# A change to a kernel

A Trainium2 kernel in raw Bass. Each change is traced through the code before it is run; then its result is given, and at the end why.

## The inputs

The reference program's inputs, by name, type and shape:

~~~text
x: float32 [128, 32, 256]
ctx_768: float32 [128, 257, 192]
L0_xattn_Wq: float32 [256, 512]
L0_xattn_Wk: float32 [192, 512]
L0_xattn_Wv: float32 [192, 512]
L0_xattn_Wo: float32 [512, 256]
L0_xattn_bo: float32 [256]
L0_attn_ln_g: float32 [256]
L0_attn_ln_b: float32 [256]
L0_attn_Wx: float32 [256, 256]
L0_attn_Ww: float32 [256, 256]
L0_attn_bw: float32 [256]
L0_attn_Wk: float32 [256, 256]
L0_attn_Wv: float32 [256, 256]
L0_attn_Wr: float32 [256, 256]
L0_attn_Wo: float32 [256, 256]
L0_ffn_U1: float32 [256, 64]
L0_ffn_V1: float32 [64, 1024]
L0_ffn_b1: float32 [1024]
L0_ffn_U2: float32 [1024, 64]
L0_ffn_V2: float32 [64, 256]
L0_ffn_b2: float32 [256]
~~~

## The kernel

This version passes the check below. Parts that the changes do not touch are left out, as marked.

~~~python
from contextlib import ExitStack
import concourse.bass as bass
import concourse.mybir as mybir
import numpy as np
F32 = mybir.dt.float32
F32R = mybir.dt.float32r
U8 = mybir.dt.uint8
ACT = mybir.ActivationFunctionType
ALU = mybir.AluOpType
AX = mybir.AxisListType
B, S, D = 128, 32, 256
L, C = 257, 192
H, DH = 8, 64
INNER = H * DH
F, R = 1024, 64
G = 8
NG = B // G
T = G * S
P = 128
LP = L + 1
LT = 2
SCALE = DH ** -0.5
EPS = 1e-5
A_MIN = 2.0 ** -25
BLK = 8
NB = S // BLK
RING = 3
BANKS = 4
PREP, HERE, POST, FFN, END = 1, 0, -1, -2, -3
FILL1 = [["Sq", "Qf", "WV"], ["O2"], [], ["Qa0"], [], ["Qa1", "H0"], ["Qb"], ["Sp", "H2"]]
FILL2 = [[], ["Y3", "Y1", "XT"], ["q0", "q2", "Y2", "XT2"], ["z", "q1", "XT3"], ["q3", "k", "Pf"], ["r"], ["v"],
         ["TP"]]
NEXT, OLD, OLDER = NG - 1, NG - 2, NG - 3
ENDING = {(NG, 0): [("Sq", OLD), ("WV", NEXT), ("Qf", OLDER)], (NG, 1): [("O2", OLD), ("Y3", OLDER), ("Y1", NEXT)],
          (NG, 2): [("Y2", OLD), ("XT2", NEXT)], (NG, 3): [("z", NEXT)], (NG, 4): [("k", NEXT), ("XT3", OLD)],
          (NG, 5): [("r", NEXT), ("Pf", OLD)], (NG, 6): [("v", NEXT), ("H0", OLD)],
          (NG, 7): [("H2", OLD), ("Qf", OLD), ("Sp", NEXT)],
          (NG + 1, 0): [("Sq", NEXT), ("Y3", OLD), ("O2", NEXT)], (NG + 1, 2): [("Y2", NEXT)],
          (NG + 1, 3): [("XT3", NEXT)], (NG + 1, 4): [("Pf", NEXT)], (NG + 1, 5): [("H0", NEXT)],
          (NG + 1, 7): [("H2", NEXT), ("Qf", NEXT), ("Y3", NEXT)]}
BEGINNING = {1: ["XT"], 2: ["q0", "q2", "q1", "q3"], 3: ["Qa0"], 5: ["Qa1"], 6: ["Qb"]}
BUSY = {("Y2", OLD): 4, ("XT2", NEXT): 5, ("H2", OLD): 2, ("Y3", OLD): 1, ("O2", NEXT): 3, ("Y2", NEXT): 9,
        ("XT3", NEXT): 1, ("Pf", NEXT): 1, ("H2", NEXT): 3, ("Qf", NEXT): 1}
TILES = {"WV": ["WV0", "WV1"]}
for pair in ("H0 H1", "H2 H3"):
    TILES[pair.split()[0]] = pair.split()
TILES.update({n: [n + "e", n + "o"] for n in ("Qa0", "Qa1", "Qb")})
TILES.update({"Sp": ["S0", "S1"], "Sq": ["S2", "S3"]})
SHIFT = {"XT": PREP, "TP": HERE}
# ... lines 50 to 54 left out
FIRST, LAST = -1, NG + 1
def fills(i, b):
# ... lines 57 to 61 left out
    for table in (FILL1, FILL2):
        part = [(n, i + SHIFT[n]) for n in table[b] if 0 <= i + SHIFT[n] < NG]
        parts.append(part)
    if i == 0 and b == 2:
        parts[0].append(("VT", 0))
    if i == 0 and b == 4:
        parts[1].append(("WZ", 0))
    return parts
def bank_table():
    table = {}
    for i in range(FIRST, LAST + 1):
        for b in range(G):
            for part in fills(i, b):
                for name, g in part:
                    for n in TILES.get(name, [name]):
                        k = len(table)
                        table[n, g] = (k % BANKS, k // BANKS + 1)
    return table
BANK = bank_table()
HATS = 9
DECAYS = 5
class Chain:
    def __init__(self, engine, sem):
        self.engine, self.sem, self.k = engine, sem, 0
    def sign(self, instruction):
        instruction.then_inc(self.sem, 1)
        self.k += 1
        return self.k
    def need(self, k):
        self.engine.wait_ge(self.sem, k)
    def link(self, instruction):
        self.need(self.sign(instruction))
def build(nc, a, out):
    with ExitStack() as ctx:
        def sb(name, shape, dt=F32):
            return ctx.enter_context(nc.sbuf_tensor(name, shape, dt))
        def ps(name, shape):
            return ctx.enter_context(nc.psum_tensor(name, shape, F32))
        def sem(name):
            return ctx.enter_context(nc.semaphore(name))
# ... lines 102 to 127 left out
        xin, xn0 = sb("xin", [P, 2, D]), sb("xn0", [P, 2, D])
# ... lines 129 to 138 left out
        at, kt, rt_, vt = (sb(n, [P, 2, T]) for n in ("at", "kt", "rt", "vt"))
        su, inv = sb("su", [P, 2 * T]), sb("inv", [P, 2 * T])
        tot, itot, pr = sb("tot", [P, T // 2]), sb("itot", [P, T // 4]), sb("pr", [P, T // 4, 4])
        wb, cf = sb("wb", [P, T // 16, NB]), sb("cf", [P, T // 16, 9])
        ke, rhat = sb("ke", [P, 2 * T]), sb("rhat", [P, 2 * T])
# ... lines 144 to 149 left out
        ob = sb("ob", [P, 2, D])
        wxt_raw, ww_raw, tail_t = hid[:, 0:2], hid[:, 2:4], hid[:, 4].rearrange("p (c b) -> p c b", c=2)
        vt_all = hid[:, 5:7].rearrange("p c t -> p (c t)")
        raw_w = qk[1][:].rearrange("p b s -> p (b s)")
        w2_raw, wo_raw, wo2_raw = raw_w[:, 0:1536], raw_w[:, 1536:2560], raw_w[:, 2560:3072]
        wq_raw = khat[:, 0:1024]
        mask_raw, bw_raw = hid[:, 7, 0:P], hid[:, 7, P:P + 2]
        scores = ps("scores", [P, 2, 512])
        ptp = ps("ptp", [P, LT, 256])
        acc = ps("acc", [P, 2, 256])
        gb = [ps(f"gb{i}", [P, 2, 256]) for i in range(BANKS)]
        wq_in, wk_in, id_in, small_in, wb_in, x_in, xb_in, vsp_in, vt_out, out_done = (
            sem(n) for n in ("wq_in", "wk_in", "id_in", "small_in", "wb_in", "x_in", "xb_in", "vsp_in", "vt_out",
                             "out_done"))
        ctxt_in = [sem(f"ctxt_in{i}") for i in range(RING)]
        ctxn_in = [sem(f"ctxn_in{i}") for i in range(RING)]
        bank_filled = [sem(f"bank_filled{i}") for i in range(BANKS)]
        bank_drained = [sem(f"bank_drained{i}") for i in range(BANKS)]
        names = ("half_ready zeros_ready small_ready scores_ready nmax_ready exp_ready probs_ready pt_ready ptev_ready "
                 "acc_ready pc_ready ptm_ready var0_ready var1_ready var2_ready rstd0_ready rstd1_ready rstd2_ready xn0_ready xn1_ready xn2_ready xb_ready ob_ready "
                 "wq_ready weights_ready wz_h_ready xt1_h_ready xt2_h_ready xt2_l_ready o_h_ready o2_h_ready tanh_ready dec_ready hat_ready dve_chain").split()
        s = {n: sem(n) for n in names}
        x_v = a["x"].rearrange("(g t p) d -> g p t d", g=NG, p=P)
        out_v = out.rearrange("(g t p) d -> g p t d", g=NG, p=P)
        ctxt_v, ctxn_v = a["ctx_t"], a["ctx_n"]
        scratch = nc.dram_tensor("tail_values", [B, INNER], F32, kind="Internal").ap()
        SMALL = [(mask_raw, a["mask"]), (bw_raw, a["bw"]), (head[:], a["head"]), (same[:], a["same"]),
                 (diag[:], a["diag"]), (vecs[:, 0:2], a["ln_g"]), (vecs[:, 2:4], a["ln_b"]),
                 (vecs[:, 6:14], a["b1"])]
        WEIGHTS = [(wv_w[:], a["wv"]), (tail_t, a["ctx_tail"]), (bo[:], a["bo"]), (wo_raw, a["wo"].rearrange("p c d -> p (c d)")),
                   (wxt_raw, a["wxt"]), (ww_raw, a["ww"]), (w2_raw[:, 0:512], a["wk2"].rearrange("p c d -> p (c d)")), (w2_raw[:, 512:1024], a["wv2"].rearrange("p c d -> p (c d)")),
                   (w2_raw[:, 1024:1536], a["wr2"].rearrange("p c d -> p (c d)")), (wo2_raw, a["wo2"].rearrange("p c d -> p (c d)")), (u1[:], a["u1"]), (v1[:], a["v1"]),
                   (u2[:], a["u2"]), (v2[:], a["v2"]), (b2[:], a["b2"])]
        W_S, W_B = 16 * len(SMALL), 16 * len(WEIGHTS)
        block = ctx.enter_context(nc.Block())
        @block.sync
        def _(sp):
            def load_t(n):
                if n >= RING:
                    sp.wait_ge(s["scores_ready"], 2 * (n - RING + 1))
                sp.dma_start(raw_t[n % RING][:], ctxt_v[n]).then_inc(ctxt_in[n % RING], 16)
            def load_n(n):
                if n >= RING:
                    sp.wait_ge(s["acc_ready"], 3 * (n - RING + 1))
                sp.dma_start(raw_n[n % RING][:], ctxn_v[n]).then_inc(ctxn_in[n % RING], 16)
            def load_x(g):
                if g > 0:
                    sp.wait_ge(s["xn0_ready"], g)
                sp.dma_start(xin[:], x_v[g]).then_inc(x_in, 16)
            def load_xb(g):
                if g > 0:
                    bank, k = BANK["Y1", g - 1]
                    sp.wait_ge(bank_drained[bank], k)
                sp.dma_start(xb[:], x_v[g]).then_inc(xb_in, 16)
            def load_tail_values(g):
                if g == 0:
                    sp.wait_ge(s["zeros_ready"], 1)
                    sp.wait_ge(vt_out, 16)
                else:
                    bank, k = BANK["WV1", g - 1]
                    sp.wait_ge(bank_filled[bank], k)
                for h in range(H):
                    cols = slice(h * DH, (h + 1) * DH)
                    for half in range(2):
                        sp.dma_start(vsp[half * 64 + h:half * 64 + 64:H, cols], scratch[g * G:(g + 1) * G, cols])\
                            .then_inc(vsp_in, 16)
            def store(g):
                bank, k = BANK["Y3", g]
                sp.wait_ge(bank_drained[bank], k)
                sp.dma_start(out_v[g], ob[:]).then_inc(out_done, 16)
            load_x(0)
            sp.dma_start(ident[:], a["ident"]).then_inc(id_in, 16)
# ... lines 222 to 226 left out
            for n in range(1, RING):
                load_t(n)
                load_n(n)
            load_x(2)
            for i in range(0, LAST + 2):
                for b in range(G):
                    n = i * G + b
                    if b == 2 and 0 <= i - 3 < NG:
                        store(i - 3)
                    if b == 2 and i < NG:
                        load_xb(i)
                    if b == 5 and i < NG:
                        load_tail_values(i)
                    if b == 7 and i + 3 < NG:
                        load_x(i + 3)
                    if n + RING < B:
                        load_t(n + RING)
                        load_n(n + RING)
            sp.wait_ge(out_done, 16 * NG)
        @block.tensor
        def _(pe):
            mm = nc.tensor.matmul
            def tile(name, g):
                bank, k = BANK[name, g]
                if k > 1:
                    pe.wait_ge(bank_drained[bank], k - 1)
                return gb[bank]
            def done(name, g, last):
                last.then_inc(bank_filled[BANK[name, g][0]], 1)
            def drained(name, g):
                bank, k = BANK[name, g]
                pe.wait_ge(bank_drained[bank], k)
            def terms(out_, factors):
                products = [(w, x) for (w_h, w_l), (x_h, x_l) in factors
                            for w, x in ((w_h, x_h), (w_l, x_h), (w_h, x_l))]
                for k, (w, x) in enumerate(products):
                    last = mm(out_, w, x, start=k == 0, stop=k == len(products) - 1)
                return last
            def turn(name, g):
                x_, ready = {"XT": (xn0, "xn0_ready"), "XT2": (xn1, "xn1_ready"), "XT3": (xn2, "xn2_ready")}[name]
                out_ = tile(name, g)
                pe.wait_ge(s[ready], g + 1)
                for t in range(2):
                    for c in range(2):
                        last = nc.tensor.transpose(out_[:, c, t * P:(t + 1) * P], x_[:, t, c * P:(c + 1) * P],
                                                   ident[:])
                done(name, g, last)
            def q(p, g):
                out_ = tile(f"q{p}", g)
                drained("XT", g)
                if g == 0 and p == 0:
                    pe.wait_ge(s["wq_ready"], 1)
                p_ = slice(p * P, (p + 1) * P)
                last = terms(out_[:, 0], [((wq_h[:, c, p_], wq_l[:, c, p_]), (xt1_h[:, c], xt1_l[:, c]))
                                          for c in range(2)])
                done(f"q{p}", g, last)
            def qk_wide(j, g):
                even, odd = tile(f"Qa{j}e", g), tile(f"Qa{j}o", g)
                drained(f"q{j}", g)
                drained(f"q{j + 2}", g)
                if g == 0 and j == 0:
                    pe.wait_ge(wk_in, 16)
                for k in range(2):
                    p = j + 2 * k
                    last_even = mm(even[:, k], wk[0:64, p, 0:P], qs[0:64, p], start=True, stop=True)
                    last_odd = mm(odd[:, k], wk[64:128, p, 0:P], qs[64:128, p], start=True, stop=True)
                done(f"Qa{j}e", g, last_even)
                done(f"Qa{j}o", g, last_odd)
            def qk_rest(g):
                even, odd = tile("Qbe", g), tile("Qbo", g)
                for j in range(2):
                    for k in range(2):
                        p, half = j + 2 * k, slice(64 * k, 64 * k + 64)
                        last_even = mm(even[half, j], wk[0:64, p, P:C], qs[0:64, p], start=True, stop=True)
                        last_odd = mm(odd[half, j], wk[64:128, p, P:C], qs[64:128, p], start=True, stop=True)
                done("Qbe", g, last_even)
                done("Qbo", g, last_odd)
            def score(n):
                g, b = n // G, n % G
                pe.wait_ge(ctxt_in[n % RING], 16 * (n // RING + 1))
                if b == 0:
                    drained("Qbo", g)
                if n > 0:
                    pe.wait_ge(s["exp_ready"], 2 * n)
                x, w = raw_t[n % RING], qk[g % 2]
                for r in range(2):
# ... lines 313 to 317 left out
            def turn_probs(n):
                pe.wait_ge(s["probs_ready"], n + 1)
                if n > 0:
                    pe.wait_ge(s["ptev_ready"], n)
                for r in range(2):
                    for t in range(LT):
                        last = nc.tensor.transpose(ptp[:, t, r * P:(r + 1) * P],
                                                   probs[n % 2][:, r, t * P:(t + 1) * P], ident[:])
                last.then_inc(s["pt_ready"], 1)
            def pv(n):
                pe.wait_ge(s["ptev_ready"], n + 1)
                pe.wait_ge(ctxn_in[n % RING], 16 * (n // RING + 1))
                if n > 0:
                    pe.wait_ge(s["pc_ready"], n)
                x = raw_n[n % RING]
                for t in range(LT):
# ... lines 334 to 340 left out
            def tail_values():
                out_ = tile("VT", 0)
                pe.wait_ge(wb_in, W_B)
                flat = out_[:].rearrange("p c t -> p (c t)")
                mm(flat, tail_t[:, 0], wv_w[:, 0].rearrange("p h d -> p (h d)"), start=True, stop=False)
                last = mm(flat, tail_t[0:64, 1], wv_w[0:64, 1].rearrange("p h d -> p (h d)"), start=False, stop=True)
                done("VT", 0, last)
            def wz_product():
                out_ = tile("WZ", 0)
                pe.wait_ge(wb_in, W_B)
                for i in range(2):
                    for j in range(2):
                        last = mm(out_[:, i], wxt_raw[:, j, i * P:(i + 1) * P], ww_raw[:, j], start=j == 0,
                                  stop=j == 1)
                done("WZ", 0, last)
            def turn_tails(g):
                out_ = tile("TP", g)
                pe.wait_ge(s["ptm_ready"], (g + 1) * G)
                for r in range(2):
                    last = mm(out_[:, 0, 0:S], ptm[g % 2][:, r].rearrange("p a b h -> p (a b h)"), diag[:],
                              start=r == 0, stop=r == 1)
                done("TP", g, last)
            def wv(g):
                out_ = [tile("WV0", g), tile("WV1", g)]
                pe.wait_ge(s["pc_ready"], (g + 1) * G)
                def head(h, w, x_, start=False, stop=False):
                    return mm(out_[h // 4][64 * (h % 2):64 * (h % 2) + 64, h % 4 // 2], w, x_, start=start, stop=stop)
# ... lines 368 to 370 left out
                drained("TP", g)
                pe.wait_ge(vsp_in, 256 * (g + 1))
                for i in range(2):
                    for h in pairs[i]:
# ... lines 375 to 382 left out
            def y1(g):
                out_ = tile("Y1", g)
                drained("WV1", g)
                if g == 0:
                    pe.wait_ge(s["weights_ready"], 1)
                for t in range(2):
                    t_ = slice(t * P, (t + 1) * P)
                    last = terms(out_[:, t], [((o_h[:, p, t_], o_l[:, p, t_]), (wo_h[:, p], wo_l[:, p]))
                                              for p in range(4)])
                done("Y1", g, last)
            def project(name, g):
                w_h, w_l = {"z": (wz_h, wz_l), "k": (w2_h[:, 0], w2_l[:, 0]), "r": (w2_h[:, 2], w2_l[:, 2])}[name]
                out_ = tile(name, g)
                if name == "z":
                    pe.wait_ge(s["xt2_l_ready"], g + 1)
                    if g == 0:
                        drained("WZ", 0)
                for o in range(2):
                    o_ = slice(o * P, (o + 1) * P)
                    last = terms(out_[:, o], [((w_h[:, c, o_], w_l[:, c, o_]), (xt2_h[:, c], xt2_l[:, c]))
                                              for c in range(2)])
                done(name, g, last)
            def v(g):
                out_ = tile("v", g)
                for t in range(2):
                    t_ = slice(t * P, (t + 1) * P)
                    last = terms(out_[:, t], [((xt2_h[:, c, t_], xt2_l[:, c, t_]), (w2_h[:, 1, c], w2_l[:, 1, c]))
                                              for c in range(2)])
                done("v", g, last)
            def s_tiles(c, g):
                even, odd = tile(f"S{2 * c}", g), tile(f"S{2 * c + 1}", g)
                pe.wait_ge(s["hat_ready"], HATS * (g + 1))
                for t in range(2):
                    t_ = slice(t * P, (t + 1) * P)
                    for i in range(NB):
                        keys = i * 2 * T + c * T + t * P
                        block = slice(i * BLK, (i + 1) * BLK)
                        for r0, out_ in ((0, even), (64, odd)):
                            last = mm(out_[:, 0, t_].rearrange("p (b i) -> p b i", i=S)[:, :, block],
                                      khat[r0:r0 + 64, keys:keys + P],
                                      rhat[r0:r0 + 64, c * T + t * P:c * T + (t + 1) * P]
                                      .rearrange("p (b i) -> p b i", i=S)[:, :, block], start=True, stop=True)
                            if (t, i) == (1, NB - 1):
                                done(f"S{2 * c + r0 // 64}", g, last)
            def o2_(g):
                out_ = tile("O2", g)
                drained("S3", g)
                drained("v", g)
                for j in range(8):
                    t, h = j // 4, j % 4
                    r0 = 64 * (h % 2)
                    last = mm(out_[r0:r0 + 64, h // 2, t * P:(t + 1) * P], vt[:, t, h * 64:(h + 1) * 64], s2[:, j],
                              start=True, stop=True)
                done("O2", g, last)
            def y2(g):
                out_ = tile("Y2", g)
                drained("O2", g)
                for t in range(2):
                    t_ = slice(t * P, (t + 1) * P)
                    last = terms(out_[:, t], [((o2_h[:, c, t_], o2_l[:, c, t_]), (wo2_h[:, c], wo2_l[:, c]))
                                              for c in range(2)])
                done("Y2", g, last)
            def pf_(g):
                out_ = tile("Pf", g)
                drained("XT3", g)
                for c in range(2):
                    last = mm(out_[:, 0], u1[:, c], xt3[:, c], start=c == 0, stop=c == 1)
                done("Pf", g, last)
            def hidden(i, g):
                even, odd = tile(f"H{i}", g), tile(f"H{i + 1}", g)
                drained("Pf", g)
                for c in range(2):
                    f = (2 * i + 2 * c) * P
                    last_even = mm(even[:, c], v1[0:64, f:f + P], pf[0:64], start=True, stop=True)
                    last_odd = mm(odd[:, c], v1[64:128, f + P:f + 2 * P], pf[64:128], start=True, stop=True)
                done(f"H{i}", g, last_even)
                done(f"H{i + 1}", g, last_odd)
            def qf_(g):
                out_ = tile("Qf", g)
                drained("H3", g)
                for c in range(8):
                    r0 = 64 * (c % 2)
                    last = mm(out_[r0:r0 + 64, 0], u2[:, c], hid[:, c], start=c < 2, stop=c > 5)
                done("Qf", g, last)
            def y3(g):
                out_ = tile("Y3", g)
                drained("Qf", g)
                for t in range(2):
                    last = mm(out_[:, t], qf[:, t * P:(t + 1) * P], v2[:], start=True, stop=True)
                done("Y3", g, last)
# ... lines 473 to 480 left out
            steps["Sp"], steps["Sq"] = lambda g: s_tiles(0, g), lambda g: s_tiles(1, g)
# ... lines 482 to 486 left out
            def stay_busy(count):
                pe.wait_ge(s["exp_ready"], 2 * B)
                for k in range(count):
                    mm(scores[:, 0, 0:256], ident[:], v1[:, 0:256], start=True, stop=True)
            pe.wait_ge(id_in, 16)
            for i in range(FIRST, LAST + 1):
                for b in range(G):
# ... lines 494 to 508 left out
        def _(act):
            go = nc.scalar.activation
            def wait_tile(name, g):
                bank, k = BANK[name, g]
                act.wait_ge(bank_filled[bank], k)
                return gb[bank]
            def drain(name, g, last):
                last.then_inc(bank_drained[BANK[name, g][0]], 1)
            def exps(n):
                act.wait_ge(s["nmax_ready"], n + 1)
                if n > 1:
                    act.wait_ge(s["ptm_ready"], n - 1)
                for r in range(2):
                    go(probs[n % 2][:, r, 0:L], scores[:, r, 0:L], ACT.Exp, bias=nmax[:, r:r + 1],
                       accum_out=rsum[:, r:r + 1]).then_inc(s["exp_ready"], 1)
            def pt_out(n):
                act.wait_ge(s["pt_ready"], n + 1)
                go(pt[:], ptp[:], ACT.Copy).then_inc(s["ptev_ready"], 1)
            def pc_out(n):
                act.wait_ge(s["acc_ready"], 3 * n + 3)
                b = n % G
                go(pc[:, :, b * S:(b + 1) * S],
                   acc[:].rearrange("p c (h s) -> p (c h) s", h=H)[:, 0:H + H // 2], ACT.Copy)\
                    .then_inc(s["pc_ready"], 1)
            def step(name, g):
                if name in ("Y1", "Y2", "Y3", "TP") or name[0] == "S":
                    return
                for n in TILES.get(name, [name]):
                    t = wait_tile(n, g)
                    if n == "XT":
                        go(xt1_h[:], t[:], ACT.Copy).then_inc(s["xt1_h_ready"], 1)
                    elif n == "XT2":
                        for c in range(2):
                            last = go(xt2[:, c], t[:, c], ACT.Identity, scale=vecs[:, c:c + 1],
                                      bias=vecs[:, 2 + c:3 + c])
                        drain(n, g, last)
                        bank, k = BANK["XT2", g]
                        act.wait_ge(bank_drained[bank], k)
                        go(xt2_h[:], xt2[:], ACT.Copy).then_inc(s["xt2_h_ready"], 1)
                    elif n == "XT3":
                        drain(n, g, go(xt3[:], t[:], ACT.Copy))
                    elif n[0] == "q":
                        drain(n, g, go(qs[:, int(n[1])], t[:, 0], ACT.Copy, scale=SCALE))
                    elif n[:2] in ("Qa", "Qb"):
                        of_batch = "p k (b s) -> p k b s"
                        if n[1] == "a":
                            h = 2 * int(n[2]) + (n[3] == "o")
                            to = qk[g % 2][:, :, 0:256].rearrange("p b (k h s) -> p k h b s", k=2, s=S)[:, :, h]
                        else:
                            to = qk[g % 2][:, :, 256:384].rearrange("p b (j o s) -> p o j b s", o=2, s=S)                                [:, int(n[2] == "o")]
                        drain(n, g, go(to, t[:].rearrange(of_batch, b=G), ACT.Copy))
                    elif n[:2] == "WV":
                        go(o_h[:, 2 * int(n[2]):2 * int(n[2]) + 2], t[:], ACT.Copy).then_inc(s["o_h_ready"], 1)
                    elif n == "VT":
                        drain(n, g, go(vt_all, t[:].rearrange("p c t -> p (c t)"), ACT.Copy))
                    elif n == "WZ":
                        go(wz_h[:], t[:], ACT.Copy).then_inc(s["wz_h_ready"], 1)
                    elif n == "z":
                        for c in range(2):
                            last = go(at[:, c], t[:, c], ACT.Tanh, scale=0.5, bias=vecs[:, 4 + c:5 + c])
                        last.then_inc(s["tanh_ready"], 1)
                        act.wait_ge(s["tanh_ready"], 2 * g + 1)
                        drain(n, g, go(at[:], at[:], ACT.Copy, scale=-0.5, bias=0.5))
                    elif n == "r":
                        go(rt_[:], t[:], ACT.Tanh, scale=0.5).then_inc(s["tanh_ready"], 1)
                        act.wait_ge(s["tanh_ready"], 2 * g + 2)
                        drain(n, g, go(rt_[:], rt_[:], ACT.Copy, scale=0.5, bias=0.5))
                    elif n == "k":
                        drain(n, g, go(kt[:], t[:], ACT.Copy))
                    elif n == "v":
                        drain(n, g, go(vt[:], t[:], ACT.Copy))
                    elif n == "O2":
                        go(o2_h[:], t[:], ACT.Copy).then_inc(s["o2_h_ready"], 1)
                    elif n == "Pf":
                        drain(n, g, go(pf[:], t[:, 0], ACT.Copy))
                    elif n[0] == "H":
                        i = int(n[1])
                        for c in range(2):
                            f = 4 * (i // 2) + 2 * c + i % 2
                            last = go(hid[:, f], t[:, c], ACT.Gelu_apprx_tanh, bias=vecs[:, 6 + f:7 + f])
                        drain(n, g, last)
                    elif n == "Qf":
                        drain(n, g, go(qf[:], t[:, 0], ACT.Copy))
            act.dma_start(wq_raw, a["wq"].rearrange("p c d -> p (c d)")).then_inc(wq_in, 16)
            for dst, src in SMALL:
                act.dma_start(dst, src).then_inc(small_in, 16)
            act.wait_ge(s["half_ready"], 1)
            go(warm[:], half[:], ACT.Exp)
            act.wait_ge(s["xn0_ready"], 1)
            act.dma_start(xin[:], x_v[1]).then_inc(x_in, 16)
            for i in range(FIRST, LAST + 1):
                for b in range(G):
                    n = i * G + b
                    before, behind = fills(i, b)
                    if i == 1 and b == 0:
                        act.wait_ge(s["small_ready"], 1)
                    if i == 0 and b == 3:
                        act.wait_ge(s["weights_ready"], 1)
                    if 0 <= n < B:
                        pt_out(n)
# ... lines 609 to 612 left out
                    if i == 0 and b == 3:
                        bank, k = BANK["VT", 0]
                        act.wait_ge(bank_drained[bank], k)
                        act.dma_start(scratch, vt_all).then_inc(vt_out, 16)
                    if 0 <= n < B:
                        pc_out(n)
# ... lines 619 to 621 left out
        def _(dve):
# ... lines 623 to 626 left out
            def wait_tile(name, g):
                bank, k = BANK[name, g]
                dve.wait_ge(bank_filled[bank], k)
                return gb[bank]
            def drain(name, g, last):
                last.then_inc(bank_drained[BANK[name, g][0]], 1)
            def drained(name, g):
                bank, k = BANK[name, g]
                dve.wait_ge(bank_drained[bank], k)
            def norm_stats(x, ln):
                for t in range(2):
                    last = v_.bn_stats(stats[:, ln, t], x[:, t])
                link(last)
                for t in range(2):
                    last = v_.bn_aggr(mv[:, ln, t], stats[:, ln, t])
                link(last)
                v_.tensor_scalar(ve[:, ln], mv[:, ln, :, 1], EPS * EPS / (1.0 + EPS) if ln == 1 else EPS, None,
                                 ALU.add).then_inc(s[f"var{ln}_ready"], 1)
            def norm_apply(x, ln, g, xn_):
                dve.wait_ge(s[f"rstd{ln}_ready"], g + 1)
                for t in range(2):
                    last = v_.tensor_scalar(xn_[:, t], x[:, t], mv[:, ln, t, 0:1], rstd[:, ln, t:t + 1],
                                            ALU.subtract, ALU.mult)
                last.then_inc(s[f"xn{ln}_ready"], 1)
            def nmaxs(n):
                dve.wait_ge(s["scores_ready"], 2 * n + 2)
                v_.tensor_reduce(nmax[:], scores[:, :, 0:L], AX.X, ALU.max, negate=True)\
                    .then_inc(s["nmax_ready"], 1)
            def norm_probs(n):
                dve.wait_ge(s["exp_ready"], 2 * n + 2)
                link(v_.reciprocal(rinv[:], rsum[:]))
                p_ = probs[n % 2]
                v_.tensor_tensor(p_[:, :, 0:L], p_[:, :, 0:L],
                                 rinv[:].rearrange("p (r o) -> p r o", o=1).to_broadcast([P, 2, L]),
                                 ALU.mult).then_inc(s["probs_ready"], 1)
            a4, su4, inv4 = (x.rearrange("p (n j) -> p n j", j=4)
                             for x in (at[:].rearrange("p c t -> p (c t)"), su[:], inv[:]))
            tot1 = tot[:].rearrange("p (n o) -> p n o", o=1)
            halves = tot[:].rearrange("p (m h) -> p m h", h=2)
            firsts = tot[:].rearrange("p (n q h) -> p n q h", q=NB, h=2)[:, :, :, 0]
            def decay(g, k, instruction):
                instruction.then_inc(s["dec_ready"], 1)
            def decayed(g, k):
                dve.wait_ge(s["dec_ready"], DECAYS * g + k)
            def step(n, g):
                if n == "ln0":
                    dve.wait_ge(x_in, 16 * (g + 1))
                    norm_stats(xin, 0)
                elif n == "xn0":
                    if g > 0:
                        bank, k = BANK["XT", g - 1]
                        dve.wait_ge(bank_filled[bank], k)
                    norm_apply(xin, 0, g, xn0)
                elif n == "xn1":
                    norm_apply(x12[g % 2], 1, g, xn1)
                elif n == "xn2":
                    norm_apply(x12[g % 2], 2, g, xn2)
                elif n == "XT":
                    t = wait_tile(n, g)
                    dve.wait_ge(s["xt1_h_ready"], g + 1)
                    drain(n, g, v_.tensor_tensor(xt1_l[:], t[:], xt1_h[:].bitcast(F32), ALU.subtract))
                elif n == "XT2":
                    dve.wait_ge(s["xt2_h_ready"], g + 1)
                    v_.tensor_tensor(xt2_l[:], xt2[:], xt2_h[:].bitcast(F32), ALU.subtract)\
                        .then_inc(s["xt2_l_ready"], 1)
                elif n[:2] == "WV":
                    j = int(n[2])
                    t = wait_tile(n, g)
                    dve.wait_ge(s["o_h_ready"], 2 * g + j + 1)
                    j_ = slice(2 * j, 2 * j + 2)
                    drain(n, g, v_.tensor_tensor(o_l[:, j_], t[:], o_h[:, j_].bitcast(F32), ALU.subtract))
                elif n == "O2":
                    t = wait_tile(n, g)
                    dve.wait_ge(s["o2_h_ready"], g + 1)
                    drain(n, g, v_.tensor_tensor(o2_l[:], t[:], o2_h[:].bitcast(F32), ALU.subtract))
                elif n == "WZ":
                    t = wait_tile(n, g)
                    dve.wait_ge(s["wz_h_ready"], 1)
                    drain(n, g, v_.tensor_tensor(wz_l[:], t[:], wz_h[:].bitcast(F32), ALU.subtract))
                elif n == "psp":
# ... lines 707 to 731 left out
                elif n == "su":
                    drained("z", g)
                    link(v_.tensor_scalar(su4[:, :, 2:3], a4[:, :, 3:4], A_MIN, None, ALU.max))
                    link(v_.scalar_tensor_tensor(su4[:, :, 1:2], a4[:, :, 2:3], A_MIN, su4[:, :, 2:3], ALU.max,
                                                 ALU.mult))
                    decay(g, 1, v_.scalar_tensor_tensor(su4[:, :, 0:1], a4[:, :, 1:2], A_MIN, su4[:, :, 1:2],
                                                        ALU.max, ALU.mult))
                    decayed(g, 1)
                    decay(g, 2, v_.scalar_tensor_tensor(tot1, a4[:, :, 0:1], A_MIN, su4[:, :, 0:1], ALU.max,
                                                        ALU.mult))
                elif n[0] == "i":
                    j = int(n[1])
                    marks[n] = sign(v_.reciprocal(inv4[:, :, j:j + 1], su4[:, :, j:j + 1]))
                elif n == "ti":
                    decayed(g, 2)
                    decay(g, 3, v_.reciprocal(itot[:].rearrange("p (m o) -> p m o", o=1), halves[:, :, 1:2]))
                elif n == "pr":
                    need(marks["i2"])
                    decay(g, 4, v_.tensor_tensor(pr[:], inv[:].rearrange("p (m h j) -> p m h j", h=2, j=4)[:, :, 1],
                                                 halves[:, :, 1:2].to_broadcast([P, T // 4, 4]), ALU.mult))
                elif n == "cf":
                    v_.tensor_copy(cf[:, :, 0:9:4], firsts[:, :, 1:NB])
                    link(v_.tensor_tensor(wb[:].rearrange("p n (q o) -> p (n q) o", o=1), halves[:, :, 0:1],
                                          halves[:, :, 1:2], ALU.mult))
                    link(v_.tensor_tensor(cf[:, :, 3:8:4], wb[:, :, 1:3], firsts[:, :, 2:4], ALU.mult))
                    decay(g, 5, v_.tensor_tensor(cf[:, :, 6:7], wb[:, :, 1:2], cf[:, :, 7:8], ALU.mult))
            GAPS = [[["psp-1"], [], ["S2-2", "S3-2", "WV0-1", "WV1-1"]],
                    [[], [], ["O2-2", "Y3-3", "Y1-1"]],
                    [["XT+1", "xn1-1"], [], []],
                    [["Y2-2"], ["XT2-1", "xn2-2"], []],
                    [[], ["su-1"], ["i0-1", "i1-1", "i2-1", "ti-1"]],
                    [["ln0+2"], ["pr-1", "cf-1"], []],
                    [["xn0+2"], [], []],
                    [[], [], ["S0-1", "S1-1"]]]
            def gap(i, b, k):
                for item in GAPS[b][k]:
                    n, g = item[:-2], i + int(item[-2:])
                    if 0 <= g < NG:
                        step(n, g)
            v_.memset(half[:], -0.5).then_inc(s["half_ready"], 1)
            step("ln0", 0)
            step("xn0", 0)
            def split(raw, hi, lo, then=None):
                link(v_.tensor_copy(hi, raw))
                last = v_.tensor_tensor(lo, raw, hi.bitcast(F32), ALU.subtract)
                if then is not None:
                    last.then_inc(then, 1)
            def constants():
                dve.wait_ge(s["wq_ready"], 1)
                v_.memset(vsp[:], 0.0).then_inc(s["zeros_ready"], 1)
                v_.memset(s2[:], 0.0)
# ... lines 783 to 795 left out
            for i in range(FIRST, LAST + 2):
                for b in range(G):
# ... lines 798 to 802 left out
                    if 0 <= n + 1 < B:
                        norm_probs(n + 1)
                    gap(i, b, 2)
                    if (i, b) == (FIRST, 3):
                        constants()
                    if (i, b) == (0, 0):
                        dve.wait_ge(wb_in, W_B)
                        split(w2_raw[:, 0:1024], *(x[:, 0:1024] for x in w2_parts))
                    if (i, b) == (0, 1):
                        split(wo_raw, wo_h[:].rearrange(whole), wo_l[:].rearrange(whole))
                    if (i, b) == (0, 2):
                        split(w2_raw[:, 1024:1536], *(x[:, 1024:1536] for x in w2_parts))
                        split(wo2_raw, wo2_h[:].rearrange(whole), wo2_l[:].rearrange(whole), s["weights_ready"])
                    if (i, b) == (0, 5):
                        step("WZ", 0)
        @block.gpsimd
        def _(pool):
            p_ = nc.gpsimd
            def drained(name, g):
                bank, k = BANK[name, g]
                pool.wait_ge(bank_drained[bank], k)
            def tail_column(n):
                g, b = n // G, n % G
                pool.wait_ge(s["probs_ready"], n + 1)
                if b == 0 and g > 1:
                    bank, k = BANK["TP", g - 2]
                    pool.wait_ge(bank_filled[bank], k)
                p_.tensor_tensor(ptm[g % 2][:, :, :, b],
                                 probs[n % 2][:, :, L - 1:L].rearrange("p r (o u) -> p r o u", o=1)
                                 .to_broadcast([P, 2, 2, H]), head[:], ALU.mult).then_inc(s["ptm_ready"], 1)
            def hat(n, g):
                done, decays = HATS * g, DECAYS * g
# ... lines 835 to 840 left out
                if n == "k0":
                    drained("k", g)
                    pool.wait_ge(s["dec_ready"], decays + 1)
                    i = p_.tensor_tensor(own[:, :, :, 0:4], k_[:, :, :, 0], su_[:, :, :, 0], ALU.mult)
                elif n == "k1":
                    i = p_.tensor_tensor(ke[:].rearrange(by_half, h=2, j=4)[:, :, 1],
                                         kt[:].rearrange("p c t -> p (c t)").rearrange(by_half, h=2, j=4)[:, :, 1],
                                         su[:].rearrange(by_half, h=2, j=4)[:, :, 1], ALU.mult)
                elif n == "k2":
                    pool.wait_ge(s["dec_ready"], decays + 3)
                    pool.wait_ge(s["hat_ready"], done + 2)
                    i = p_.tensor_tensor(own[:, :, :, 4:8], ke[:].rearrange(of_block, q=NB, h=2, j=4)[:, :, :, 1],
                                         itot[:].rearrange("p (n q o) -> p q n o", q=NB, o=1)
                                         .to_broadcast([P, NB, T // 16, 4]), ALU.mult)
                elif n == "k3":
                    pool.wait_ge(s["hat_ready"], done + 1)
                    i = p_.tensor_tensor(ke[:].rearrange(of_block, q=NB, h=2, j=4)[:, :, :, 0], own[:, :, :, 0:4],
                                         tot[:].rearrange("p (n q h) -> p q n h", q=NB, h=2)[:, :, :, 1:2]
                                         .to_broadcast([P, NB, T // 16, 4]), ALU.mult)
                elif n[0] == "x":
                    q = int(n[1])
                    pool.wait_ge(s["dec_ready"], decays + 5)
                    pool.wait_ge(s["hat_ready"], done + 4)
                    n_blocks = "p (n i) -> p n i"
                    i = p_.tensor_tensor(
                        khat[:, q * 2 * T:(q + 1) * 2 * T].rearrange(n_blocks, i=S)[:, :, 0:q * BLK]
                        .rearrange("p n (b e) -> p n b e", e=BLK),
                        ke[:].rearrange(n_blocks, i=S)[:, :, 0:q * BLK].rearrange("p n (b e) -> p n b e", e=BLK),
                        cf[:, :, 3 * q - 3:4 * q - 3].rearrange("p n (b o) -> p n b o", o=1)
                        .to_broadcast([P, T // 16, q, BLK]), ALU.mult)
                else:
                    h = int(n[1])
                    drained("r", g)
                    pool.wait_ge(s["dec_ready"], decays + 4)
                    factor = pr[:] if h else inv[:].rearrange(by_half, h=2, j=4)[:, :, 0]
                    i = p_.tensor_tensor(rhat[:].rearrange(by_half, h=2, j=4)[:, :, h],
                                         rt_[:].rearrange("p c t -> p (c t)").rearrange(by_half, h=2, j=4)[:, :, h],
                                         factor, ALU.mult)
                i.then_inc(s["hat_ready"], 1)
            def rows(x):
                return x[:].rearrange("p (o d) -> p o d", o=1).to_broadcast([P, 2, D])
            def residual(g):
                if g == 0:
                    pool.wait_ge(wb_in, W_B)
                pool.wait_ge(xb_in, 16 * (g + 1))
                p_.tensor_tensor(xb[:], xb[:], rows(bo), ALU.add).then_inc(s["xb_ready"], 1)
            def residual2(g):
                drained("Y2", g)
                if g > 0:
                    pool.wait_ge(out_done, 16 * g)
                p_.tensor_tensor(ob[:], x12[g % 2][:], rows(b2), ALU.add).then_inc(s["ob_ready"], 1)
            def rstds(ln, g):
                pool.wait_ge(s[f"var{ln}_ready"], g + 1)
                p_.tensor_tensor(rstd[:, ln], ve[:, ln], half[:], ALU.pow).then_inc(s[f"rstd{ln}_ready"], 1)
            STEPS = [[[], []], [[], ["ln1-1"]], [[], []], [["ln2-2"], []], [[], ["xb+0"]],
                     [["ln0+2", "k0-1", "k1-1"], ["k2-1", "k3-1", "x1-1", "x2-1", "x3-1"]], [[], ["r0-1", "r1-1"]],
                     [[], ["ob-2"]]]
            def part(i, b, k):
                for item in STEPS[b][k]:
                    name, g = item[:-2], i + int(item[-2:])
                    if 0 <= g < NG:
                        if name[:2] == "ln":
                            rstds(int(name[2]), g)
                        elif name == "xb":
                            residual(g)
                        elif name == "ob":
                            residual2(g)
                        else:
                            hat(name, g)
            pool.wait_ge(s["half_ready"], 1)
            rstds(0, 0)
            pool.wait_ge(small_in, W_S)
            for i in range(FIRST, LAST + 1):
                for b in range(G):
# ... lines 915 to 919 left out
def causal_mask():
    t = np.arange(P)
    key, query = t[:, None], t[None, :]
    return ((key // S == query // S) & (key <= query)).astype(np.float32)
def chunks(w, p=P):
    return np.ascontiguousarray(w.reshape(-1, p, w.shape[-1]).transpose(1, 0, 2))
def kernel(x, ctx_768, L0_xattn_Wq, L0_xattn_Wk, L0_xattn_Wv, L0_xattn_Wo, L0_xattn_bo, L0_attn_ln_g,
# ... lines 927 to 950 left out
    def column(v):
        return np.ascontiguousarray(np.asarray(v).reshape(-1, P).T)
    def rows(v):
        return np.ascontiguousarray(np.broadcast_to(np.asarray(v), (P, D)))
# ... lines 955 to 968 left out
    a = {n: nc.dram_tensor(f"in_{n}", v.shape, mybir.dt.from_np(v.dtype), kind="ExternalInput").ap()
         for n, v in arrays.items()}
    out = nc.dram_tensor("out", (B * S, D), F32, kind="ExternalOutput").ap()
# ... lines 972 to 975 left out
~~~

## The check

Each version is built for the chip and then run in the instruction-level simulator with its race detector on. The run must end, and the outputs must be finite and agree with the reference within bounds. A version can fail by a data race, a semaphore race, a deadlock, NaN or inf, wrong values, a read of memory that it has not written, or a refusal by the build. The simulator fills memory that was never written with NaN and refuses most reads of bytes that still belong to an earlier tile. The race detector takes semaphore waits and drains, with what follows from them, as order. Queue order serves between TensorE's matmuls and transposes, except in the row-tile case below; on another engine it does not order a compute instruction's write after an earlier compute instruction's read, whatever the distance. It also counts as data races, when nothing orders them, two engines on one PSUM bank and 32-partition quadrant, reads included; two matmuls from different row tiles of one tiling mode into one bank and quadrant; and two Pool instructions in which different Q7 cores both read or both write the same 16 partitions, the cores being counted from each operand's start partition. A wait on an engine's compute instruction covers its earlier compute instructions. Most reads of SBUF or PSUM bytes last written under another tensor's name are refused, padding included.

## Change 1, to the kernel above

~~~diff
--- before.py
+++ after.py
@@ -27,8 +27,8 @@
 RING = 3
 BANKS = 4
 PREP, HERE, POST, FFN, END = 1, 0, -1, -2, -3
-FILL1 = [["Sq", "Qf", "WV"], ["O2"], [], ["Qa0"], [], ["Qa1", "H0"], ["Qb"], ["Sp", "H2"]]
-FILL2 = [[], ["Y3", "Y1", "XT"], ["q0", "q2", "Y2", "XT2"], ["z", "q1", "XT3"], ["q3", "k", "Pf"], ["r"], ["v"],
+FILL1 = [["Sq", "Qf", "WV"], ["O2"], [], ["Qa0"], ["Qa1"], ["Qb"], [], ["Sp", "H0", "H2"]]
+FILL2 = [[], ["Y3", "Y1", "XT"], ["Y2", "XT2", "q0", "q2"], ["z", "q1", "q3", "XT3"], ["k"], ["r"], ["Pf", "v"],
          ["TP"]]
 NEXT, OLD, OLDER = NG - 1, NG - 2, NG - 3
 ENDING = {(NG, 0): [("Sq", OLD), ("WV", NEXT), ("Qf", OLDER)], (NG, 1): [("O2", OLD), ("Y3", OLDER), ("Y1", NEXT)],
@@ -78,7 +78,7 @@
                         table[n, g] = (k % BANKS, k // BANKS + 1)
     return table
 BANK = bank_table()
-HATS = 9
+HATS = 7
 DECAYS = 5
 class Chain:
     def __init__(self, engine, sem):
@@ -167,7 +167,7 @@
         bank_drained = [sem(f"bank_drained{i}") for i in range(BANKS)]
         names = ("half_ready zeros_ready small_ready scores_ready nmax_ready exp_ready probs_ready pt_ready ptev_ready "
                  "acc_ready pc_ready ptm_ready var0_ready var1_ready var2_ready rstd0_ready rstd1_ready rstd2_ready xn0_ready xn1_ready xn2_ready xb_ready ob_ready "
-                 "wq_ready weights_ready wz_h_ready xt1_h_ready xt2_h_ready xt2_l_ready o_h_ready o2_h_ready tanh_ready dec_ready hat_ready dve_chain").split()
+                 "wq_ready weights_ready wz_h_ready xt1_h_ready xt2_h_ready xt2_l_ready o_h_ready o2_h_ready tanh_ready dec_ready hat_ready rhat_ready dve_chain").split()
         s = {n: sem(n) for n in names}
         x_v = a["x"].rearrange("(g t p) d -> g p t d", g=NG, p=P)
         out_v = out.rearrange("(g t p) d -> g p t d", g=NG, p=P)
@@ -237,8 +237,8 @@
                         load_xb(i)
                     if b == 5 and i < NG:
                         load_tail_values(i)
-                    if b == 7 and i + 3 < NG:
-                        load_x(i + 3)
+                    if b == 0 and 3 <= i + 2 < NG:
+                        load_x(i + 2)
                     if n + RING < B:
                         load_t(n + RING)
                         load_n(n + RING)
@@ -412,6 +412,7 @@
             def s_tiles(c, g):
                 even, odd = tile(f"S{2 * c}", g), tile(f"S{2 * c + 1}", g)
                 pe.wait_ge(s["hat_ready"], HATS * (g + 1))
+                pe.wait_ge(s["rhat_ready"], 2 * (g + 1))
                 for t in range(2):
                     t_ = slice(t * P, (t + 1) * P)
                     for i in range(NB):
@@ -567,12 +568,10 @@
                         for c in range(2):
                             last = go(at[:, c], t[:, c], ACT.Tanh, scale=0.5, bias=vecs[:, 4 + c:5 + c])
                         last.then_inc(s["tanh_ready"], 1)
-                        act.wait_ge(s["tanh_ready"], 2 * g + 1)
+                        act.wait_ge(s["tanh_ready"], g + 1)
                         drain(n, g, go(at[:], at[:], ACT.Copy, scale=-0.5, bias=0.5))
                     elif n == "r":
-                        go(rt_[:], t[:], ACT.Tanh, scale=0.5).then_inc(s["tanh_ready"], 1)
-                        act.wait_ge(s["tanh_ready"], 2 * g + 2)
-                        drain(n, g, go(rt_[:], rt_[:], ACT.Copy, scale=0.5, bias=0.5))
+                        drain(n, g, go(rt_[:], t[:], ACT.Tanh, scale=0.5))
                     elif n == "k":
                         drain(n, g, go(kt[:], t[:], ACT.Copy))
                     elif n == "v":
@@ -668,6 +667,7 @@
                 instruction.then_inc(s["dec_ready"], 1)
             def decayed(g, k):
                 dve.wait_ge(s["dec_ready"], DECAYS * g + k)
+            by_half = "p (m h j) -> p m h j"
             def step(n, g):
                 if n == "ln0":
                     dve.wait_ge(x_in, 16 * (g + 1))
@@ -747,22 +747,30 @@
                     decay(g, 3, v_.reciprocal(itot[:].rearrange("p (m o) -> p m o", o=1), halves[:, :, 1:2]))
                 elif n == "pr":
                     need(marks["i2"])
-                    decay(g, 4, v_.tensor_tensor(pr[:], inv[:].rearrange("p (m h j) -> p m h j", h=2, j=4)[:, :, 1],
+                    decay(g, 5, v_.tensor_tensor(pr[:], inv[:].rearrange("p (m h j) -> p m h j", h=2, j=4)[:, :, 1],
                                                  halves[:, :, 1:2].to_broadcast([P, T // 4, 4]), ALU.mult))
+                elif n == "rh":
+                    drained("r", g)
+                    decayed(g, 5)
+                    for h, factor in enumerate((inv[:].rearrange(by_half, h=2, j=4)[:, :, 0], pr[:])):
+                        v_.scalar_tensor_tensor(rhat[:].rearrange(by_half, h=2, j=4)[:, :, h],
+                                                rt_[:].rearrange("p c t -> p (c t)").rearrange(by_half, h=2, j=4)
+                                                [:, :, h], 1.0, factor, ALU.add, ALU.mult)\
+                            .then_inc(s["rhat_ready"], 1)
                 elif n == "cf":
                     v_.tensor_copy(cf[:, :, 0:9:4], firsts[:, :, 1:NB])
                     link(v_.tensor_tensor(wb[:].rearrange("p n (q o) -> p (n q) o", o=1), halves[:, :, 0:1],
                                           halves[:, :, 1:2], ALU.mult))
                     link(v_.tensor_tensor(cf[:, :, 3:8:4], wb[:, :, 1:3], firsts[:, :, 2:4], ALU.mult))
-                    decay(g, 5, v_.tensor_tensor(cf[:, :, 6:7], wb[:, :, 1:2], cf[:, :, 7:8], ALU.mult))
+                    decay(g, 4, v_.tensor_tensor(cf[:, :, 6:7], wb[:, :, 1:2], cf[:, :, 7:8], ALU.mult))
             GAPS = [[["psp-1"], [], ["S2-2", "S3-2", "WV0-1", "WV1-1"]],
                     [[], [], ["O2-2", "Y3-3", "Y1-1"]],
                     [["XT+1", "xn1-1"], [], []],
                     [["Y2-2"], ["XT2-1", "xn2-2"], []],
-                    [[], ["su-1"], ["i0-1", "i1-1", "i2-1", "ti-1"]],
-                    [["ln0+2"], ["pr-1", "cf-1"], []],
-                    [["xn0+2"], [], []],
-                    [[], [], ["S0-1", "S1-1"]]]
+                    [[], ["su-1"], ["ti-1", "i0-1"]],
+                    [[], ["cf-1"], ["i1-1"]],
+                    [["i2-1", "pr-1"], [], ["rh-1", "ln0+2"]],
+                    [[], ["S0-1", "S1-1"], ["xn0+2"]]]
             def gap(i, b, k):
                 for item in GAPS[b][k]:
                     n, g = item[:-2], i + int(item[-2:])
@@ -812,6 +820,7 @@
                         split(wo_raw, wo_h[:].rearrange(whole), wo_l[:].rearrange(whole))
                     if (i, b) == (0, 2):
                         split(w2_raw[:, 1024:1536], *(x[:, 1024:1536] for x in w2_parts))
+                        link(v_.tensor_scalar(wo2_raw, wo2_raw, 0.5, None, ALU.mult))
                         split(wo2_raw, wo2_h[:].rearrange(whole), wo2_l[:].rearrange(whole), s["weights_ready"])
                     if (i, b) == (0, 5):
                         step("WZ", 0)
@@ -859,7 +868,7 @@
                                          .to_broadcast([P, NB, T // 16, 4]), ALU.mult)
                 elif n[0] == "x":
                     q = int(n[1])
-                    pool.wait_ge(s["dec_ready"], decays + 5)
+                    pool.wait_ge(s["dec_ready"], decays + 4)
                     pool.wait_ge(s["hat_ready"], done + 4)
                     n_blocks = "p (n i) -> p n i"
                     i = p_.tensor_tensor(
@@ -868,14 +877,6 @@
                         ke[:].rearrange(n_blocks, i=S)[:, :, 0:q * BLK].rearrange("p n (b e) -> p n b e", e=BLK),
                         cf[:, :, 3 * q - 3:4 * q - 3].rearrange("p n (b o) -> p n b o", o=1)
                         .to_broadcast([P, T // 16, q, BLK]), ALU.mult)
-                else:
-                    h = int(n[1])
-                    drained("r", g)
-                    pool.wait_ge(s["dec_ready"], decays + 4)
-                    factor = pr[:] if h else inv[:].rearrange(by_half, h=2, j=4)[:, :, 0]
-                    i = p_.tensor_tensor(rhat[:].rearrange(by_half, h=2, j=4)[:, :, h],
-                                         rt_[:].rearrange("p c t -> p (c t)").rearrange(by_half, h=2, j=4)[:, :, h],
-                                         factor, ALU.mult)
                 i.then_inc(s["hat_ready"], 1)
             def rows(x):
                 return x[:].rearrange("p (o d) -> p o d", o=1).to_broadcast([P, 2, D])
@@ -893,8 +894,8 @@
                 pool.wait_ge(s[f"var{ln}_ready"], g + 1)
                 p_.tensor_tensor(rstd[:, ln], ve[:, ln], half[:], ALU.pow).then_inc(s[f"rstd{ln}_ready"], 1)
             STEPS = [[[], []], [[], ["ln1-1"]], [[], []], [["ln2-2"], []], [[], ["xb+0"]],
-                     [["ln0+2", "k0-1", "k1-1"], ["k2-1", "k3-1", "x1-1", "x2-1", "x3-1"]], [[], ["r0-1", "r1-1"]],
-                     [[], ["ob-2"]]]
+                     [["k0-1", "k1-1"], ["k2-1", "k3-1", "x1-1", "x2-1", "x3-1"]], [[], []],
+                     [["ln0+2"], ["ob-2"]]]
             def part(i, b, k):
                 for item in STEPS[b][k]:
                     name, g = item[:-2], i + int(item[-2:])
~~~

### Trace

**1. The diff, hunk by hunk.**
- FILL1/FILL2: order of the `gb` tiles; Qa1 to b4, Qb to b5, H0 to b7, q3 to b3, Pf to b6, Y2/XT2 ahead of q0/q2.
- HATS 9 to 7; semaphore `rhat_ready` added.
- SP: `load_x(i + 2)` at b 0 instead of `load_x(i + 3)` at b 7.
- PE `s_tiles` waits `rhat_ready >= 2*(g+1)`.
- ACT: z waits `tanh_ready >= g+1`; r writes a bare tanh into `rt_`.
- DVE: pr and cf swap decay numbers; new step "rh" writes `rhat`; GAPS reordered; `wo2_raw` halved in place.
- Pool: r0/r1 removed; x waits decays + 4; ln0 moves to b 7.

**2. Counts.** Hats per group are k0, k1, k2, k3, x1, x2, x3, which is 7 = HATS. Pool waits `done + 2`, `+ 1` and `+ 4` refer to the first four, still in that order. Decays are 1 and 2 (su, b4), 3 (ti, b4), 4 (cf, b5), 5 (pr, b6), which is the program order. Pool x waits 4, and cf carries 4. rh waits 5, and pr carries 5. `rhat_ready` gains 2 per group. `tanh_ready` gains one per group, for z only, so the waits are 1, 2, ..., 16. All agree.

**3. Bank order, middle trip.** Numbering the tiles: b0 S2 0, S3 1, Qf 2, WV0 3, WV1 4; b1 O2 5, Y3 6, Y1 7, XT 8; b2 Y2 9, XT2 10, q0 11, q2 12; b3 Qa0 13-14, z 15, q1 16, q3 17, XT3 18; b4 Qa1 19-20, k 21; b5 Qb 22-23, r 24; b6 Pf 25, v 26; b7 S0 27, S1 28, H0 29, H1 30, H2 31, H3 32, TP 33. Tile m waits for the drain of m-4. Qa0e waits for Y2, drained by DVE at b3 gap 0: closed. q3 waits for Qa0e, which ACT drains in the earlier part. Qa1e waits for z, Qbe for XT3, r for Qa1o, Pf for k, v for Qbe: all drained by ACT in fill order.

**4. Can H2 deadlock?** H2 and H3 now sit in the same part as S0 and S1 and wait for their drains, which DVE issues at b7 gap 1. If DVE must first do a maximum whose score PE issues after this part, there is a cycle. PE's loop is left out. The printed passing code gives a bound: WV1 (4) already waits for S2 (0) in one part, with S2 drained at b0 gap 2, behind `norm_probs(n + 1)`. That needs score n+1 and its exps first. The same loop therefore issues score n+1 ahead of the first part, and ACT its exps ahead of WV. Gap 1 asks for less than gap 2. No cycle.

**5. What S0 itself needs.** Pool hats at b5 need cf (b5 gap 1) and k (b4). rh is at b6 gap 2, with r drained by ACT at b5. H0 needs Pf, drained at b6. None lies after DVE's b7 gap 1.

**6. First and last trips.** At i = 0: XT 11, VT 12, q0 13, q2 14, Qa0 15-16, q1 17, q3 18, Qa1 19-20, WZ 21, Qb 22-23, TP 24. WZ is drained by DVE at (0,5), and the next user is WV0 (25) at i = 1. At i = 15 the q/Qa/Qb tiles drop out: Y2 8, XT2 9, z 10, XT3 11, k 12, r 13, Pf 14, v 15, S0 16, S1 17, H0 18, H1 19, H2 20. H2 waits for S0 again, as in step 4. In ENDING, r is at (16,5), rh(15) at (16,6), and Sp at (16,7): in order.

**7. xin.** x_v[1] comes from ACT after xn0(0). SP's `load_x(2)` waits `xn0_ready >= 2`, which xn0(1) gives at (-1,7) gap 2. Before that DVE needs ln0(1) at (-1,6), rstd from Pool at (-1,7), and probabilities 0, whose loads precede `load_x(2)`. `load_x(3)` is at i = 1 and waits for xn0(2) at (0,7). DVE there needs raw_t of n = 8, issued by SP at step 5. The last trip is i = 13, group 15. ln0(g) reads at (g-2, 6), after the load at (g-2, 0). Groups 0 to 15 are each loaded once, one DMA in flight, so the Trainium skill's warning on two DMAs sharing a semaphore ("DMA: Bandwidth & Descriptors") does not bite.

**8. Is rh ordered after its inputs?** `drained("r", g)` covers the tanh, which signs `bank_drained` itself. i0, i1 and i2 precede pr; `need(marks["i2"])` covers them, and `decayed(g, 5)` covers pr. The Trainium skill ("VectorE: DVE Perf Modes") warns that same-engine read-after-write needs a semaphore; these waits supply it. i0 reads su after `decayed(g, 1)`.

**9. Writes after reads.** DVE now reads inv, pr and `rt_`. inv(g+1) is written at the next b4. In between DVE waits for S0's fill, PE waited `rhat_ready` before that fill, and the chain closes. The same covers pr, tot and cf. ACT rewrites `rt_` at the next b5, after it waited for r's fill, which PE makes after its `rhat_ready` wait for the group before. rhat(g+1) at b6 comes after DVE waited for the fill of S3(g) at b0. hid is rewritten at b7 after ACT waited for Qf's fill; pf after H's fills; `vt` at b6 after O2 was filled and read.

**10. The value change.** sigmoid(r) = 0.5(tanh(r/2) + 1). rhat becomes (tanh + 1) × factor, twice the old. S, O2 and Y2 products are linear in it, and `wo2_raw` is halved. The S and Y2 evacuations are left out; their form is not guessed. O2's high/low split scales exactly with 2.

**11. The halving.** It happens at (0,2) in qk[1], after `wb_in` was waited at (0,0). `link` waits before the split reads it. `weights_ready` comes after the low part, and ACT waits for it at (0,3) before Qa0(1) writes qk[1]. Qa1 and Qb come later still.

**12. Operands.** `scalar_tensor_tensor` takes (out, in0, scalar, in1, op0, op1) as in su. Shapes are all [128, 64, 4], in SBUF and from partition 0, so the different-quadrant hazard is absent. `by_half` is now defined in the DVE block. The name "rh" meets no printed branch ahead of its own. One semaphore more leaves the count below the 256 on the core, of which some are reserved.

**13. Row tiles.** S0/S1 and H0/H1 take consecutive numbers, hence different banks. A bank returns only after its drain, so no two row tiles or engines of successive tiles meet in it.

**14. Weighing.** No fault found. The riskiest new access is H2 taking S0's bank inside one part. The b7 gap 1 drain closes it, with the WV1/S2 precedent fixing the score's place. Remaining doubt lies in the left-out loops and evacuations. The forecast is a pass.

Verdict before the run: it passes the check (chance of passing: 86 in 100).

### Result

The version passed the check. It also gave the right result on a Trainium2 chip.

## Why change 1 passed

A near version failed with a data race:

~~~text
RaceCondition: Single-core race (core 0)
READ(ke) without proper synchronization with prior op WRITE(ke) which is Pool instruction #31, but this READ is only synchronized with Pool instructions through #29.
Prior Instruction I-12543 :  PL TensorTensor out=[dt.float32@ke_set+4:[[512, 128], [8, 64], [1, 4]]] in=[dt.float32@kt_set+4:[[512, 128], [8, 64], [1, 4]], dt.float32@su_set+4:[[512, 128], [8, 64], [1, 4]]] op=AluOpType.mult  update:S[hat_ready]++1
[cut]
~~~

From that version to this one (the hunks that bear on the fault; 10 others are left out):

~~~diff
--- before.py
+++ after.py
@@ -79,5 +79,5 @@
     return table
 BANK = bank_table()
-HATS = 9
+HATS = 7
 DECAYS = 5
 class Chain:
@@ -869,12 +878,4 @@
                         cf[:, :, 3 * q - 3:4 * q - 3].rearrange("p n (b o) -> p n b o", o=1)
                         .to_broadcast([P, T // 16, q, BLK]), ALU.mult)
-                else:
-                    h = int(n[1])
-                    drained("r", g)
-                    pool.wait_ge(s["dec_ready"], decays + 4)
-                    factor = pr[:] if h else inv[:].rearrange(by_half, h=2, j=4)[:, :, 0]
-                    i = p_.tensor_tensor(rhat[:].rearrange(by_half, h=2, j=4)[:, :, h],
-                                         rt_[:].rearrange("p c t -> p (c t)").rearrange(by_half, h=2, j=4)[:, :, h],
-                                         factor, ALU.mult)
                 i.then_inc(s["hat_ready"], 1)
             def rows(x):
@@ -894,10 +895,8 @@
                 p_.tensor_tensor(rstd[:, ln], ve[:, ln], half[:], ALU.pow).then_inc(s[f"rstd{ln}_ready"], 1)
             STEPS = [[[], []], [[], ["ln1-1"]], [[], []], [["ln2-2"], []], [[], ["xb+0"]],
-                     [["ln0+2"], ["r0-1", "r1-1"]],
-                     [["k0-1", "k1-1", "k2-1", "k3-1", "x1-1", "x2-1", "x3-1"], []], [[], ["ob-2"]]]
-            AT_END = {(5, 0): ["k0-1", "k1-1"], (5, 1): ["k2-1", "k3-1", "x1-1", "x2-1", "x3-1"], (6, 0): [],
-                      (6, 1): ["r0-1", "r1-1"]}
+                     [["k0-1", "k1-1"], ["k2-1", "k3-1", "x1-1", "x2-1", "x3-1"]], [[], []],
+                     [["ln0+2"], ["ob-2"]]]
             def part(i, b, k):
-                for item in AT_END[b, k] if i >= NG and (b, k) in AT_END else STEPS[b][k]:
+                for item in STEPS[b][k]:
                     name, g = item[:-2], i + int(item[-2:])
                     if 0 <= g < NG:
~~~

The change was most easily broken in the positional counting of `hat_ready`. `k2` reads the half of `ke` that `k1` writes, and its only wait on that write is `pool.wait_ge(s["hat_ready"], done + 2)`. That wait is right only if `k1` makes one of the first two increments of its group. This version's `STEPS` puts `"k0-1", "k1-1"` first. The hat step's `else` branch is gone and `HATS = 7`, so 7g + 2 is `k1`, 7g + 4 is `k3`, and `s_tiles` waits for a complete group.

The near version kept nine hats but ran `["r0-1", "r1-1"]` at (5, 1), ahead of `k0` and `k1` at (6, 0). The second increment then came from `r1`, while `k1` made the fourth. The message's prior write, into `ke_set+4` from `kt_set+4` and `su_set+4`, is `k1`. It does not print the reader, which is likely `k2`. #31 against #29 fits two increments too few, though the Pool loop is left out. `done + 4` would likewise have stopped at `k1` instead of `k3` (not run).

The kernel before the change was protected by running `r0` and `r1` at (6, 1), after all seven other hats. The deciding rule, a semaphore wait for Pool write then read, comes from the message. The Trainium skill states it only across different Q7 cores.

The trace in hindsight. The forecast was right. Step 2 decided it: seven hats, with `done + 2`, `+ 1` and `+ 4` meeting `k0` to `k3` in that order. Recounted and matching: the 34 tiles of a middle trip (0 to 33), H2 as 31 waiting for S0 as 27, WZ 21 before WV0 25, H2 as 20 at i = 15, and loads of groups 3 to 15 for i = 1 to 13. Step 14 named H2's bank as the riskiest access; the near run shows the hat order was the sharper risk, already closed in step 2. Step 4 rested on PE's left-out loop and step 10 left the S and Y2 evacuations open; the pass settles both for this check, and the correct chip result supports the scaling.

To carry over. When steps that share one counting semaphore are moved, added or removed, list each group's increments in issue order and check that every `done + k` wait still lands on the write its reader needs, as well as that the total matches.
